# Per-bank handshakes and a one-block-late reduction in the final relation layer

A Trainium2 kernel in raw Bass, reviewed for correctness before it was run.

## The reference

~~~python
import numpy as np
import jax
import jax.numpy as jnp
def _softmax(x, axis=-1):
    return jax.nn.softmax(x, axis=axis)
def _gelu(x):
    return jax.nn.gelu(x, approximate=True)
def _silu(x):
    return jax.nn.silu(x)
def _sigmoid(x):
    return jax.nn.sigmoid(x)
def _layernorm(x, axis=-1, eps=1e-05):
    m = jnp.mean(x, axis=axis, keepdims=True)
    v = jnp.var(x, axis=axis, keepdims=True)
    return (x - m) / jnp.sqrt(v + eps)
def _scatter_add(tgt, idx, src, axis=0):
    return tgt.at[idx].add(src)
def _segment_sum(src, seg, n):
    return jax.ops.segment_sum(src, seg, n)
kernel_name = 'mk_gnn_resnorm_d4_gnn_r16_a645b5'
def setup_inputs(seed: int=0):
    np.random.seed(seed)
    _w = jnp.asarray
    def _rec_inputs():
        import jax
        import jax.numpy as jnp
        _gk = jax.random.key(seed)
        x = -0.0005121 + 1.001 * jax.random.normal(jax.random.fold_in(_gk, 1), (3125, 64), jnp.float32)
        src = jax.random.randint(jax.random.fold_in(_gk, 2), (100000,), 0, 3125, jnp.int32)
        dst = jax.random.randint(jax.random.fold_in(_gk, 3), (100000,), 0, 3125, jnp.int32)
        _o = jnp.argsort(dst, stable=True)
        src = src[_o]
        dst = dst[_o]
        edge_attr_4 = jax.random.uniform(jax.random.fold_in(_gk, 12), (100000, 4), jnp.float32, 0.0, 1)
        edge_type_9 = jax.random.randint(jax.random.fold_in(_gk, 14), (100000,), 0, 9, jnp.int32)
        node_vec = jax.random.uniform(jax.random.fold_in(_gk, 15), (3125,), jnp.float32, 0.0, 31.9963)
        return (x, src, dst, edge_attr_4, edge_type_9, node_vec)
    x, src, dst, edge_attr_4, edge_type_9, node_vec = _rec_inputs()
    def _L0_gnn_setup():
        import jax, jax.numpy as jnp
        import numpy as np
        N = 3125
        E = 50000
        IN = 64
        H = 4
        D = 16
        OH = H * D
        SCALE = float(np.sqrt(IN))
        LN_EPS = 1e-05
        key = jax.random.key(seed)
        ks = jax.random.split(key, 16)
        w = 0.05
        return {'feats': jax.random.normal(ks[0], (N, IN), jnp.float32), 'Wq': jax.random.normal(ks[1], (IN, OH), jnp.float32) * w, 'bq': jnp.zeros((OH,), jnp.float32), 'Wk': jax.random.normal(ks[2], (IN, OH), jnp.float32) * w, 'bk': jnp.zeros((OH,), jnp.float32), 'Wv': jax.random.normal(ks[3], (IN, OH), jnp.float32) * w, 'bv': jnp.zeros((OH,), jnp.float32), 'Wo': jax.random.normal(ks[4], (OH, OH), jnp.float32) * w, 'bo': jnp.zeros((OH,), jnp.float32), 'Wf': jax.random.normal(ks[5], (IN, OH), jnp.float32) * w, 'bf': jnp.zeros((OH,), jnp.float32), 'gamma': jnp.ones((OH,), jnp.float32), 'beta': jnp.zeros((OH,), jnp.float32), 'src': jax.random.randint(ks[6], (E,), 0, N, jnp.int32), 'dst': jax.random.randint(ks[7], (E,), 0, N, jnp.int32)}
    _L0_gnn_all = _L0_gnn_setup()
    _L0_gnn_in = {k: v for k, v in _L0_gnn_all.items() if k in ('Wq', 'bq', 'Wk', 'bk', 'Wv', 'bv', 'Wo', 'bo', 'Wf', 'bf', 'gamma', 'beta')}
    del _L0_gnn_all
    def _L1_gnn_setup():
        import jax, jax.numpy as jnp
        import numpy as np
        N = 3125
        E = 50000
        C = 64
        key = jax.random.key(seed)
        ks = jax.random.split(key, 16)
        s = 0.05
        x = jax.random.normal(ks[0], (N, C), jnp.float32)
        edge_attr = jax.random.uniform(ks[1], (E, 4), dtype=jnp.float32)
        edge_index = jax.random.randint(ks[2], (2, E), 0, N)
        deg_hist = jax.random.uniform(ks[3], (N,), dtype=jnp.float32) * 32.0
        W = jax.random.normal(ks[4], (C, C), jnp.float32) * s
        We = jax.random.normal(ks[5], (3, C), jnp.float32) * s
        be = jnp.zeros((C,), jnp.float32)
        Wpre = jax.random.normal(ks[6], (3 * C, C), jnp.float32) * s
        bpre = jnp.zeros((C,), jnp.float32)
        A_S = 4 * 3
        Wpost = jax.random.normal(ks[7], ((A_S + 1) * C, C), jnp.float32) * s
        bpost = jnp.zeros((C,), jnp.float32)
        Wih = jax.random.normal(ks[8], (C, 3 * C), jnp.float32) * s
        bih = jnp.zeros((3 * C,), jnp.float32)
        Whh = jax.random.normal(ks[9], (C, 3 * C), jnp.float32) * s
        bhh = jnp.zeros((3 * C,), jnp.float32)
        return dict(x=x, edge_attr=edge_attr, deg_hist=deg_hist, W=W, We=We, be=be, Wpre=Wpre, bpre=bpre, Wpost=Wpost, bpost=bpost, Wih=Wih, bih=bih, Whh=Whh, bhh=bhh, edge_index=edge_index)
    _L1_gnn_all = _L1_gnn_setup()
    _L1_gnn_in = {k: v for k, v in _L1_gnn_all.items() if k in ('W', 'We', 'be', 'Wpre', 'bpre', 'Wpost', 'bpost', 'Wih', 'bih', 'Whh', 'bhh')}
    del _L1_gnn_all
    def _L2_gnn_setup():
        import jax, jax.numpy as jnp
        import numpy as np
        N_NODES = 6250
        N_EDGES = 100000
        D_IN, D_HID, D_OUT = (64, 128, 64)
        def _gin_conv(h, src, dst, Wa, ba, Wb, bb, num_nodes):
            agg = jax.ops.segment_sum(h[src], dst, num_segments=num_nodes)
            z = h + agg
            z = jax.nn.relu(z @ Wa + ba)
            return z @ Wb + bb
        key = jax.random.key(seed)
        ks = jax.random.split(key, 12)
        s = lambda d: 1.0 / np.sqrt(d)
        return {'x': jax.random.normal(ks[0], (N_NODES, D_IN), dtype=jnp.float32), 'edge_index': jax.random.randint(ks[1], (2, N_EDGES), 0, N_NODES, dtype=jnp.int64), 'W1a': jax.random.uniform(ks[2], (D_IN, D_HID), jnp.float32, -s(D_IN), s(D_IN)), 'b1a': jnp.zeros((D_HID,), jnp.float32), 'W1b': jax.random.uniform(ks[3], (D_HID, D_HID), jnp.float32, -s(D_HID), s(D_HID)), 'b1b': jnp.zeros((D_HID,), jnp.float32), 'W2a': jax.random.uniform(ks[4], (D_HID, D_HID), jnp.float32, -s(D_HID), s(D_HID)), 'b2a': jnp.zeros((D_HID,), jnp.float32), 'W2b': jax.random.uniform(ks[5], (D_HID, D_HID), jnp.float32, -s(D_HID), s(D_HID)), 'b2b': jnp.zeros((D_HID,), jnp.float32), 'Wlin': jax.random.uniform(ks[6], (D_HID, D_OUT), jnp.float32, -s(D_HID), s(D_HID)), 'blin': jnp.zeros((D_OUT,), jnp.float32)}
    _L2_gnn_all = _L2_gnn_setup()
    _L2_gnn_in = {k: v for k, v in _L2_gnn_all.items() if k in ('W1a', 'b1a', 'W1b', 'b1b', 'W2a', 'b2a', 'W2b', 'b2b', 'Wlin', 'blin')}
    del _L2_gnn_all
    def _L3_gnn_setup():
        import jax, jax.numpy as jnp
        import numpy as np
        N_NODES = 6250
        HIDDEN = 64
        N_REL = 9
        N_LAYERS = 3
        N_EDGES = 62500
        key = jax.random.key(seed)
        k1, k2, k3, k4, k5 = jax.random.split(key, 5)
        edge_index = jax.random.randint(k1, (2, N_EDGES), 0, N_NODES, dtype=jnp.int64)
        edge_type = jax.random.randint(k2, (N_EDGES,), 0, N_REL, dtype=jnp.int64)
        embeddings = jax.random.uniform(k3, (N_NODES, HIDDEN), dtype=jnp.float32)
        weights = jax.random.uniform(k4, (N_LAYERS, 2 * N_REL, HIDDEN, HIDDEN), dtype=jnp.float32)
        biases = jax.random.uniform(k5, (N_LAYERS, 2 * N_REL, HIDDEN), dtype=jnp.float32)
        return {'edge_index': edge_index, 'edge_type': edge_type, 'embeddings': embeddings, 'weights': weights, 'biases': biases}
    _L3_gnn_all = _L3_gnn_setup()
    _L3_gnn_in = {k: v for k, v in _L3_gnn_all.items() if k in ('weights', 'biases')}
    del _L3_gnn_all
    return {'x': x, 'src': src, 'dst': dst, 'edge_attr_4': edge_attr_4, 'edge_type_9': edge_type_9, 'node_vec': node_vec, 'L0_gnn_Wq': _L0_gnn_in['Wq'], 'L0_gnn_bq': _L0_gnn_in['bq'], 'L0_gnn_Wk': _L0_gnn_in['Wk'], 'L0_gnn_bk': _L0_gnn_in['bk'], 'L0_gnn_Wv': _L0_gnn_in['Wv'], 'L0_gnn_bv': _L0_gnn_in['bv'], 'L0_gnn_Wo': _L0_gnn_in['Wo'], 'L0_gnn_bo': _L0_gnn_in['bo'], 'L0_gnn_Wf': _L0_gnn_in['Wf'], 'L0_gnn_bf': _L0_gnn_in['bf'], 'L0_gnn_gamma': _L0_gnn_in['gamma'], 'L0_gnn_beta': _L0_gnn_in['beta'], 'L1_gnn_W': _L1_gnn_in['W'], 'L1_gnn_We': _L1_gnn_in['We'], 'L1_gnn_be': _L1_gnn_in['be'], 'L1_gnn_Wpre': _L1_gnn_in['Wpre'], 'L1_gnn_bpre': _L1_gnn_in['bpre'], 'L1_gnn_Wpost': _L1_gnn_in['Wpost'], 'L1_gnn_bpost': _L1_gnn_in['bpost'], 'L1_gnn_Wih': _L1_gnn_in['Wih'], 'L1_gnn_bih': _L1_gnn_in['bih'], 'L1_gnn_Whh': _L1_gnn_in['Whh'], 'L1_gnn_bhh': _L1_gnn_in['bhh'], 'L2_gnn_W1a': _L2_gnn_in['W1a'], 'L2_gnn_b1a': _L2_gnn_in['b1a'], 'L2_gnn_W1b': _L2_gnn_in['W1b'], 'L2_gnn_b1b': _L2_gnn_in['b1b'], 'L2_gnn_W2a': _L2_gnn_in['W2a'], 'L2_gnn_b2a': _L2_gnn_in['b2a'], 'L2_gnn_W2b': _L2_gnn_in['W2b'], 'L2_gnn_b2b': _L2_gnn_in['b2b'], 'L2_gnn_Wlin': _L2_gnn_in['Wlin'], 'L2_gnn_blin': _L2_gnn_in['blin'], 'L3_gnn_weights': _L3_gnn_in['weights'], 'L3_gnn_biases': _L3_gnn_in['biases']}
def reference(x, src, dst, edge_attr_4, edge_type_9, node_vec, L0_gnn_Wq, L0_gnn_bq, L0_gnn_Wk, L0_gnn_bk, L0_gnn_Wv, L0_gnn_bv, L0_gnn_Wo, L0_gnn_bo, L0_gnn_Wf, L0_gnn_bf, L0_gnn_gamma, L0_gnn_beta, L1_gnn_W, L1_gnn_We, L1_gnn_be, L1_gnn_Wpre, L1_gnn_bpre, L1_gnn_Wpost, L1_gnn_bpost, L1_gnn_Wih, L1_gnn_bih, L1_gnn_Whh, L1_gnn_bhh, L2_gnn_W1a, L2_gnn_b1a, L2_gnn_W1b, L2_gnn_b1b, L2_gnn_W2a, L2_gnn_b2a, L2_gnn_W2b, L2_gnn_b2b, L2_gnn_Wlin, L2_gnn_blin, L3_gnn_weights, L3_gnn_biases):
    import jax
    import jax.numpy as jnp
    def _L0_gnn_ref(feats, Wq, bq, Wk, bk, Wv, bv, Wo, bo, Wf, bf, gamma, beta, src, dst):
        import jax, jax.numpy as jnp
        import numpy as np
        N = 3125
        E = 50000
        IN = 64
        H = 4
        D = 16
        OH = H * D
        SCALE = float(np.sqrt(IN))
        LN_EPS = 1e-05
        n = feats.shape[0]
        q = (feats @ Wq + bq).reshape(n, H, D)
        k = (feats @ Wk + bk).reshape(n, H, D)
        v = (feats @ Wv + bv).reshape(n, H, D)
        score = jnp.sum(k[src] * q[dst], axis=-1)
        score = jnp.exp(jnp.clip(score / SCALE, -5.0, 5.0))
        wv = jax.ops.segment_sum(v[src] * score[..., None], dst, num_segments=n)
        z = jax.ops.segment_sum(score, dst, num_segments=n)
        wv = wv / (z[..., None] + 1.0)
        o = wv.reshape(n, OH) @ Wo + bo
        h = feats @ Wf + bf + o
        mu = jnp.mean(h, axis=-1, keepdims=True)
        var = jnp.var(h, axis=-1, keepdims=True)
        ln = (h - mu) * jax.lax.rsqrt(var + LN_EPS) * gamma + beta
        return h + ln
    def _L1_gnn_ref(x, edge_attr, deg_hist, W, We, be, Wpre, bpre, Wpost, bpost, Wih, bih, Whh, bhh, edge_index):
        import jax, jax.numpy as jnp
        import numpy as np
        N = 3125
        E = 50000
        C = 64
        n_nodes = x.shape[0]
        m = x @ W
        src, dst = (edge_index[0], edge_index[1])
        ew = edge_attr[:, 3:4]
        ea = edge_attr[:, :3] @ We + be
        xi = ew * m[dst]
        xj = ew * m[src]
        ea = ew * ea
        h = jnp.concatenate([xi, xj, ea], axis=-1) @ Wpre + bpre
        ones = jnp.ones((h.shape[0],), h.dtype)
        cnt = jax.ops.segment_sum(ones, dst, num_segments=n_nodes)
        safe = jnp.maximum(cnt, 1.0)[:, None]
        s1 = jax.ops.segment_sum(h, dst, num_segments=n_nodes)
        s2 = jax.ops.segment_sum(h * h, dst, num_segments=n_nodes)
        mean = s1 / safe
        mean_sq = s2 / safe
        std = jnp.sqrt(jax.nn.relu(mean_sq - mean * mean) + 1e-05)
        has = (cnt > 0)[:, None]
        mn = jnp.where(has, jax.ops.segment_min(h, dst, num_segments=n_nodes), 0.0)
        mx = jnp.where(has, jax.ops.segment_max(h, dst, num_segments=n_nodes), 0.0)
        agg = jnp.concatenate([mean, mn, mx, std], axis=-1)
        deg = jnp.maximum(cnt, 1.0)[:, None]
        avg_log = jnp.mean(jnp.log(deg_hist + 1.0))
        logd = jnp.log(deg + 1.0)
        o1 = agg
        o2 = o1 * (logd / avg_log)
        o3 = o2 * (avg_log / logd)
        out = jnp.concatenate([o1, o2, o3], axis=-1)
        out = jnp.concatenate([m, out], axis=-1) @ Wpost + bpost
        gi = out @ Wih + bih
        gh = x @ Whh + bhh
        ir, iz, i_n = jnp.split(gi, 3, axis=-1)
        hr, hz, h_n = jnp.split(gh, 3, axis=-1)
        r = jax.nn.sigmoid(ir + hr)
        z = jax.nn.sigmoid(iz + hz)
        n = jnp.tanh(i_n + r * h_n)
        return (1.0 - z) * n + z * x
    def _L2_gnn_ref(x, edge_index, W1a, b1a, W1b, b1b, W2a, b2a, W2b, b2b, Wlin, blin):
        import jax, jax.numpy as jnp
        import numpy as np
        N_NODES = 6250
        N_EDGES = 100000
        D_IN, D_HID, D_OUT = (64, 128, 64)
        def _gin_conv(h, src, dst, Wa, ba, Wb, bb, num_nodes):
            agg = jax.ops.segment_sum(h[src], dst, num_segments=num_nodes)
            z = h + agg
            z = jax.nn.relu(z @ Wa + ba)
            return z @ Wb + bb
        n = x.shape[0]
        src, dst = (edge_index[0], edge_index[1])
        h = jax.nn.relu(_gin_conv(x, src, dst, W1a, b1a, W1b, b1b, n))
        h = jax.nn.relu(_gin_conv(h, src, dst, W2a, b2a, W2b, b2b, n))
        return h @ Wlin + blin
    def _L3_gnn_ref(edge_index, edge_type, embeddings, weights, biases):
        import jax, jax.numpy as jnp
        import numpy as np
        N_NODES = 6250
        HIDDEN = 64
        N_REL = 9
        N_LAYERS = 3
        N_EDGES = 62500
        N, E = embeddings.shape
        L = weights.shape[0]
        R = weights.shape[1] // 2
        idx0 = edge_index[0]
        idx1 = edge_index[1]
        rel0 = edge_type
        rel1 = edge_type + R
        output = embeddings
        for l in range(L):
            T = jnp.einsum('ne,reo->rno', embeddings, weights[l])
            m0 = T[rel0, idx0] + biases[l][rel0]
            m1 = T[rel1, idx1] + biases[l][rel1]
            m = jnp.concatenate([m0, m1], axis=0)
            d = jnp.concatenate([idx0, idx1], axis=0)
            s = jax.ops.segment_sum(m, d, num_segments=N)
            cnt = jax.ops.segment_sum(jnp.ones((d.shape[0],), m.dtype), d, num_segments=N)
            hidden = jnp.where(cnt[:, None] > 0, s / jnp.maximum(cnt, 1.0)[:, None], 0.0)
            if l + 1 < L:
                hidden = jax.nn.relu(hidden)
            output = hidden
        return output
    edge_index = jnp.stack([src, dst])
    x = _layernorm(x + _L0_gnn_ref(x, L0_gnn_Wq, L0_gnn_bq, L0_gnn_Wk, L0_gnn_bk, L0_gnn_Wv, L0_gnn_bv, L0_gnn_Wo, L0_gnn_bo, L0_gnn_Wf, L0_gnn_bf, L0_gnn_gamma, L0_gnn_beta, src, dst), axis=-1)
    x = _layernorm(x + _L1_gnn_ref(x, edge_attr_4, node_vec, L1_gnn_W, L1_gnn_We, L1_gnn_be, L1_gnn_Wpre, L1_gnn_bpre, L1_gnn_Wpost, L1_gnn_bpost, L1_gnn_Wih, L1_gnn_bih, L1_gnn_Whh, L1_gnn_bhh, edge_index), axis=-1)
    x = _layernorm(x + _L2_gnn_ref(x, edge_index, L2_gnn_W1a, L2_gnn_b1a, L2_gnn_W1b, L2_gnn_b1b, L2_gnn_W2a, L2_gnn_b2a, L2_gnn_W2b, L2_gnn_b2b, L2_gnn_Wlin, L2_gnn_blin), axis=-1)
    x = _layernorm(x + _L3_gnn_ref(edge_index, edge_type_9, x, L3_gnn_weights, L3_gnn_biases), axis=-1)
    return x
_drawn_inputs = setup_inputs
def setup_inputs(seed=0):
    import zlib
    import numpy as np
    out = dict(_drawn_inputs(seed))
    spreads = {'L0_gnn_bq': (0.0, 0.8),
     'L0_gnn_bk': (0.0, 2.0),
     'L0_gnn_bv': (0.0, 0.1),
     'L0_gnn_bo': (0.0, 0.1),
     'L0_gnn_bf': (0.0, 0.1),
     'L0_gnn_gamma': (1.0, 0.2),
     'L0_gnn_beta': (0.0, 0.1),
     'L1_gnn_be': (0.0, 0.8),
     'L1_gnn_bpre': (0.0, 2.0),
     'L1_gnn_bpost': (0.0, 2.0),
     'L1_gnn_bih': (0.0, 0.8),
     'L1_gnn_bhh': (0.0, 0.8),
     'L2_gnn_b1a': (0.0, 2.0),
     'L2_gnn_b1b': (0.0, 0.411),
     'L2_gnn_b2a': (0.0, 2.0),
     'L2_gnn_b2b': (0.0, 2.0),
     'L2_gnn_blin': (0.0, 0.52)}
    factors = {'edge_attr_4': 30.807,
     'node_vec': 8.0,
     'L0_gnn_Wq': 8.0,
     'L0_gnn_Wk': 8.0,
     'L0_gnn_Wv': 4.691,
     'L1_gnn_We': 8.0,
     'L1_gnn_Wpre': 2.78,
     'L1_gnn_Whh': 6.483}
    for name, (base, spread) in spreads.items():
        noise = np.random.default_rng([zlib.crc32(name.encode()), seed]).standard_normal(out[name].shape)
        drawn = base * np.exp(spread * noise) if base else spread * noise
        out[name] = jnp.asarray(drawn.astype(out[name].dtype))
    for name, factor in factors.items():
        out[name] = (out[name] * factor).astype(out[name].dtype)
    return out
~~~

## The kernel before

This version passed the check below.

Parts that the change does not touch are left out, as marked.

~~~python
from contextlib import ExitStack, nullcontext
import concourse.bass as bass
from concourse import mybir
F32 = mybir.dt.float32
BF16 = mybir.dt.bfloat16
I32 = mybir.dt.int32
I16 = mybir.dt.int16
U8 = mybir.dt.uint8
ALU = mybir.AluOpType
ACT = mybir.ActivationFunctionType
X_AXIS = mybir.AxisListType.X
P = 128
N, E, C, R = 3125, 100000, 64, 9
NB = 25
NP = NB * P
NV = N // NB
HEADS, HD = 4, 16
SLOTS = 16
REC = 6
EP, EW = 80, 1250
ROW = 125
NROW = E // ROW
NSTAGE = 2
STEPS = 6400
SP_ = STEPS // P
HI = 25
GW = 512
DIGITS = (0, 3, 8, 11, 16, 19, 22)
BINS = 64
BIG = 1.0e30
EPS = 1e-5
KV = 2 * C + 3
LREC = 8 * SLOTS
GBUF = SLOTS * KV
OWN = 3 * C + 3
GROUPS = [list(range(g, min(g + 4, NB))) for g in range(0, NB, 4)]
PAIRS = [list(range(g, min(g + 2, NB))) for g in range(0, NB, 2)]
def build(nc, a, out):
    dram = lambda name, shape, dt=F32: nc.dram_tensor(name, shape, dt, kind="Internal").ap()
# ... lines 40 to 55 left out
    with ExitStack() as ctx:
        sb = lambda name, shape, dt=F32: ctx.enter_context(nc.sbuf_tensor(name, shape, dt))
        sem = lambda name: ctx.enter_context(nc.semaphore(name))
# ... lines 59 to 87 left out
        G = [at(0, P, SLOTS, KV), at(GBUF, P, SLOTS, KV)]
# ... lines 89 to 226 left out
        tp = ctx.enter_context(nc.psum_tensor("tp", [P, 2, 512], F32))
        mm = ctx.enter_context(nc.psum_tensor("mm", [P, 2, 512], F32))
        l3 = ctx.enter_context(nc.psum_tensor("l3", [P, 3, 512], F32))
        hist = ctx.enter_context(nc.psum_tensor("hist", [P, 512], F32))
# ... lines 231 to 299 left out
        NCONST = 13
        NW = 42
        TP_H1 = 8 * len(GROUPS) + 1
        HALVES = [GROUPS[0:3], GROUPS[3:]]
        W1T = T2[0:C, 1100:1100 + C]
        MM_MLP = [2 + 2 * len(GROUPS) + 3 * len(PAIRS), 2 + 4 * len(GROUPS) + 3 * len(PAIRS)]
        NG = len(GROUPS)
        LAG = 8
# ... lines 308 to 319 left out
        WMAX = 64 * (NB - 1) + 32 + SLOTS
# ... lines 321 to 333 left out
        S = lambda k: small[:, k, :]
        SI = lambda k: smallI[:, k, :]
# ... lines 336 to 340 left out
        def _(sp):
# ... lines 342 to 344 left out
            dst_rows = a["dst"].rearrange("(p n) -> p n", p=EP)
            dma(dst_next[0:EP - 1], dst_rows[1:, 0:1], allow_slow_non_contiguous=True).then_inc(edges_in, 16)
            dma(dst_next[EP - 1:], dst_rows[EP - 1:, EW - 1:]).then_inc(edges_in, 16)
            dma(src_sb, a["src"].rearrange("(p n) -> p n", p=EP)).then_inc(edges_in, 16)
# ... lines 349 to 437 left out
        def _(pool):
# ... lines 439 to 442 left out
            pool.iota(laneI[:], pattern=[[1, P]], base=0, channel_multiplier=0,
                      allow_small_or_imprecise_dtypes=True).then_inc(consts, 1)
            pool.iota(codeI[:], pattern=[[1, NB * R]], base=0, channel_multiplier=0,
                      allow_small_or_imprecise_dtypes=True).then_inc(consts, 1)
            pool.memset(ident[:], 0.0)
            pool.memset(ones[:], 1.0).then_inc(consts, 1)
# ... lines 449 to 490 left out
            pool.iota(colI, pattern=[[1, GW]], base=0, channel_multiplier=0,
                      allow_small_or_imprecise_dtypes=True).then_inc(col_ready, 1)
            pool.wait_ge(w_spread, 1)
            pool.affine_select(out=Wslots[:], in_=Wslots[:], compare_op=ALU.is_ge, fill=0.0, base=0,
# ... lines 495 to 562 left out
        def _(pe):
            ring = {"tp": 0, "mm": 0}
            def transpose_group(aps):
# ... lines 566 to 568 left out
                for j, ap in enumerate(aps):
                    last = pe.transpose(tp[0:ap.shape[1], k % 2, j * P:(j + 1) * P], ap, ident[:])
                last.then_inc(tp_full, 1)
                ring["tp"] = k + 1
            def transpose_all(src, w=None):
# ... lines 574 to 576 left out
            def product_group(parts):
# ... lines 578 to 580 left out
                for rows, cols, terms in parts:
                    for t, (l, r) in enumerate(terms):
                        last = pe.matmul(mm[0:rows, k % 2, cols[0]:cols[1]], l, r,
                                         start=(t == 0), stop=(t == len(terms) - 1))
                last.then_inc(mm_full, 1)
                ring["mm"] = k + 1
            cols = lambda b: slice(b * P, (b + 1) * P)
            pe.wait_ge(consts, NCONST)
            pe.wait_ge(descents_found, 1)
            pe.matmul(l3[:, 2, 0:2], ones[0:EP, :], descents, start=True, stop=True).then_inc(descents_summed, 1)
            pe.wait_ge(unsorted_known, 1)
            flag = pe.value_load(unsorted[0:1, 0:1], min_val=0, max_val=1)
            with pe.If(flag > 0):
                with pe.Fori(0, EW) as i:
                    pe.wait_ge(column_ready, i + 1)
                    pe.matmul(l3[:, 2, 0:P], colF.to_broadcast([P, P]), ident[:], start=True, stop=True).then_inc(
                        column_spread, 1)
            pe.wait_ge(consts, NCONST)
# ... lines 599 to 616 left out
            pe.wait_ge(plan_done, STARTS)
            pe.matmul(l3[0:P - 1, 1, 0:1], ident[:, 1:P], S(START_)[:, 0:1], start=True, stop=True).then_inc(
                plan_sums, 1)
            pe.wait_ge(plan_done, BINNED)
            pe.matmul(l3[:, 2, 0:BINS], triU[:], own_bin[:], start=True, stop=False)
            pe.matmul(l3[:, 2, 0:BINS], ones[:], reach[:, 1:], start=False, stop=True).then_inc(plan_sums, 1)
            pe.wait_ge(plan_done, MAXIMA)
            pe.transpose(l3[0:NB, 0, 0:P], S(BLKMAX_), ident[:]).then_inc(plan_sums, 1)
            pe.wait_ge(plan_done, ROUNDS)
            pe.matmul(l3[:, 1, 0:NB], bcast[:, 0], triI[:], start=True, stop=True)
            pe.matmul(l3[:, 1, NB:2 * NB], bcast[:, 0], triE[:], start=True, stop=True)
            pe.matmul(l3[:, 1, 2 * NB:3 * NB], bcast[:, 1], ident[0:NB, 0:NB], start=True, stop=True).then_inc(
                plan_sums, 1)
            def clear_counts():
                pe.matmul(l3[:, 0, :], zerosb[:, 0:P], zerosb[:], start=True, stop=True)
            def count_slots(hot):
                for j in range(4):
                    last = pe.matmul(l3[:, 0, :], identB[:], hot[:, j], start=False, stop=True, skip_group_check=True)
                return last
            def transpose_counts(done):
                pe.wait_ge(at_ready, done)
                pe.wait_ge(a_copied, done)
                for c in range(GW // P):
                    last = pe.transpose(tp[:, 0, c * P:(c + 1) * P], packed[:, c * P:(c + 1) * P], ident[:])
                last.then_inc(at_full, 1)
            pe.wait_ge(tp_evac, ring["tp"])
            pe.wait_ge(mm_evac, ring["mm"])
            pe.wait_ge(steps_in, 16)
            pe.wait_ge(oh_ready, 1)
            pe.wait_ge(hist_oh, 1)
            pe.matmul(hist[:, 0:NB * R], zerosb[:, 0:P], zerosb[:, 0:NB * R], start=True, stop=True)
            clear_counts()
            def count_types(n, g, u):
                pe.wait_ge(hist_oh, g + 2)
                for j in range(8):
                    last = pe.matmul(hist[:, 0:NB * R], oh_lo[:, u, :, j], oh_hi[n][u][:, :, j],
                                     start=False, stop=True, skip_group_check=True)
                last.then_inc(hist_mm, 1)
            pe.drain().then_inc(at_full, 1)
            pairs = pe.value_load(totI[0:1, 0:1], min_val=HI + 1, max_val=STEPS // 2 - 8)
            def step0(i, u, with_hist):
                if True:
                    word = pe.value_load(stepW[0:1, bass.ds(2 * i + u, 1)], min_val=0, max_val=WMAX)
                    new = word & 32
# ... lines 661 to 672 left out
            with aligned(pe, 0, HI) as i:
                for u in range(2):
                    step0(i, u, True)
            with aligned(pe, HI, pairs) as i:
                for u in range(2):
# ... lines 678 to 685 left out
            for g in GROUPS:
                product_group([(P, (C * j, C * (j + 1)), [(T1[0:C + 1, cols(b)], Wo[:])])
                               for j, b in enumerate(g)])
            pe.wait_ge(mm_evac, ring["mm"])
            for half, done in zip(HALVES, (X1A, X1)):
# ... lines 691 to 694 left out
                for pair in PAIRS:
                    if half[0][0] <= pair[0] <= half[-1][-1]:
                        product_group([(P, (4 * C * j, 4 * C * j + 3 * C), [(T2[0:C + 1, cols(b)], Wabm[:])])
                                       for j, b in enumerate(pair)])
            def step1(i, u, with_hist):
                pe.wait_ge(attrs_in[u], 16 * (i + 1))
                pe.matmul(tp[0:3 * SLOTS, u, 0:P], eam[u].rearrange("p s k -> p (s k)"), ident[:],
                          start=True, stop=True).then_inc(attrsT_full, 1)
                pe.wait_ge(attrsT_ready, 2 * i + u + 1)
                pe.wait_ge(h_ready, 2 * i + u + 1)
                for j in range(2):
                    last = pe.matmul(mm[:, j, :], eaT[u], Wslots[:, 8 * j:8 * j + 8].rearrange("p s c -> p (s c)"),
                                     start=True, stop=True)
                last.then_inc(edge_terms, 1)
                if with_hist:
                    count_types(1, 2 * i + u + 2 * HI, u)
# ... lines 711 to 713 left out
            with aligned(pe, 0, HI) as i:
                for u in range(2):
                    step1(i, u, True)
            with pe.Fori(HI, pairs) as i:
                for u in range(2):
                    step1(i, u, False)
            pe.wait_ge(edges_counted, 1)
            pe.matmul(l3[:, 2, 0:1], ones[:], totF[:, 0:1], start=True, stop=True).then_inc(edges_known, 1)
            pe.wait_ge(sums_done, AGG)
            for h in range(2):
# ... lines 724 to 726 left out
            for g in GROUPS:
                product_group([(P, (P * j, P * (j + 1)),
                                [(aggT[h][:, cols(b)], Wagg[:, h].rearrange("p a c -> p (a c)")) for h in range(2)])
                               for j, b in enumerate(g)])
            pe.wait_ge(sums_done, OUT)
            transpose_all(lambda b: sR[:, b])
            for pair in PAIRS:
                parts = []
                for j, b in enumerate(pair):
                    o = 4 * C * j
                    xb, ob = T2[0:C + 1, cols(b)], T1[0:C + 1, cols(b)]
                    parts += [(P, (o, o + 2 * C), [(xb, Whh[:, 0:2 * C]), (ob, Wih[:, 0:2 * C])]),
                              (P, (o + 2 * C, o + 3 * C), [(ob, Wih[:, 2 * C:])]),
# ... lines 740 to 747 left out
            def conv_terms(c, b, lo, hi):
# ... lines 749 to 751 left out
                for t in range(lo, hi):
                    last = pe.matmul(conv_banks[c][b % len(conv_banks[c])][:, 0:w], atL[n % 5][:, cols(t)],
                                     parts[:, t].rearrange("p k c -> p (k c)"), start=(t == 0), stop=(t == NB - 1))
                if hi == NB:
                    last.then_inc(conv_full, 1)
            span = lambda g: slice(g[0] * P, (g[-1] + 1) * P)
            zT, hTs = {}, {}
# ... lines 759 to 762 left out
            def first_a(gi):
                pe.wait_ge(tp_evac, zT[gi])
                product_group([(P, (0, P * len(GROUPS[gi])), [(W1a[:], T1[0:C, span(GROUPS[gi])])])])
            def first_b(gi):
                pe.wait_ge(mm_evac, MM_MLP[0] + 2 * gi + 1)
                n = len(GROUPS[gi])
                product_group([(P, (0, P * n), [(W1b[:], ring2(0, gi, n))])])
            def first_h(gi):
                pe.wait_ge(mm_evac, MM_MLP[0] + 2 * gi + 2)
                transpose_group([hT[:, cols(b)] for b in GROUPS[gi]])
            def second_z(gi):
                pe.wait_ge(z_done, NG + gi + 1)
                pe.wait_ge(tp_evac, ring["tp"])
                for j, b in enumerate(GROUPS[gi]):
                    last = pe.transpose(tp[:, 0, j * P:(j + 1) * P], h1R[:, b], ident[:])
                last.then_inc(tp_full, 1)
                ring["tp"] += 1
                zT[gi] = ring["tp"]
            def second_a(gi):
                pe.wait_ge(tp_evac, zT[gi])
                n = len(GROUPS[gi])
                product_group([(P, (0, P * n), [(W2a[:], ring2(0, gi, n))])])
            def second_b(gi):
                if gi:
                    pe.wait_ge(x_done, X2 + gi)
                pe.wait_ge(mm_evac, MM_MLP[1] + 3 * gi + 1)
                n = len(GROUPS[gi])
                product_group([(P, (0, P * n), [(W2b[:], ring2(1, gi, n))])])
            def second_lin(gi):
                pe.wait_ge(mm_evac, MM_MLP[1] + 3 * gi + 2)
                n = len(GROUPS[gi])
                h2 = ring2(2, gi, n)
                product_group([(P, (C * j, C * (j + 1)), [(h2[:, cols(j)], Wlin[:]), (ones[0:1, :], rowsB[0:1, 3])])
                               for j in range(n)])
            def third_x(gi):
                pe.wait_ge(x_done, X2 + gi + 1)
                pe.wait_ge(tp_evac, ring["tp"])
                for j, b in enumerate(GROUPS[gi]):
                    last = pe.transpose(tp[0:C, 0, j * P:(j + 1) * P], x1R[:, b], ident[:])
                last.then_inc(tp_full, 1)
                ring["tp"] += 1
                hTs[gi] = ring["tp"]
            def relations(b):
                if b % 4 == 0:
                    pe.wait_ge(tp_evac, hTs[b // 4])
                if b:
                    pe.wait_ge(l3_used, b)
                    pe.wait_ge(l3_usedA, b)
                for j in range(3):
                    last = pe.matmul(rel_banks[j][:, 0:6 * C], T1[0:C + 1, cols(b)],
                                     Wrel[:, 6 * j:6 * j + 6].rearrange("k r n -> k (r n)"), start=True, stop=True)
                last.then_inc(l3_full, 1)
            def layers(conv):
                if conv:
                    pe.wait_ge(parts_ready, 1)
                for b in range(NB):
                    if conv:
                        conv_begin(0, b)
                        conv_terms(0, b, 0, NB)
                    for gi, g in enumerate(GROUPS):
                        if b == g[-1] + 1:
                            first_z(gi)
                        if b == g[-1] + 2:
                            first_a(gi)
                        if b == g[-1] + 3:
                            first_b(gi)
                        if b == g[-1] + 4:
                            first_h(gi)
                head = lambda lo, hi: conv_terms(1, 0, lo, hi) if conv else None
                first_a(NG - 2)
                if conv:
                    conv_begin(1, 0)
                    pe.wait_ge(parts_ready, 2)
                head(0, 4)
                first_z(NG - 1)
                first_b(NG - 2)
                if conv:
                    pe.wait_ge(parts_ready, 3)
                head(4, 8)
                first_a(NG - 1)
                first_h(NG - 2)
                if conv:
                    pe.wait_ge(parts_ready, 4)
                head(8, 12)
                first_b(NG - 1)
                if conv:
                    pe.wait_ge(parts_ready, 5)
                head(12, 16)
                first_h(NG - 1)
                for gi in range(4, NG):
                    if conv:
                        pe.wait_ge(parts_ready, gi + 2)
                    head(GROUPS[gi][0], GROUPS[gi][-1] + 1)
                for s in range(SLOTS3):
                    tail = conv and 0 < s < NB
                    if tail:
                        if s == 1:
# ... lines 860 to 881 left out
            with pe.If(big < 1):
                layers(True)
            ring.update(at_x2)
            with pe.If(big > 0):
                layers(False)
        @block.scalar
        def _(act):
# ... lines 889 to 931 left out
            for j, k in enumerate(("L0_gnn_gamma", "L0_gnn_beta", "L1_gnn_bpre", "L2_gnn_blin")):
                w(rowsB[:, j], row(a[k]).to_broadcast([P, C]))
            w(Wrel[0:C], a["L3_gnn_weights"][2].rearrange("r k n -> k r n"))
            w(Wrel[C:C + 1], a["L3_gnn_biases"][2:3])
            assert n == NW
            copy_all(T1, C)
            copy_transposed(W1T, C, C)
            act.wait_ge(x_in, 32)
# ... lines 940 to 954 left out
            with aligned(act, 0, pairs) as i:
                for u in range(2):
# ... lines 957 to 968 left out
                    for j in range(0, 4, 2):
# ... lines 970 to 972 left out
                        for k in range(2):
                            last = act.activation(onehotA[:, j + k], distance[k], ACT.Relu,
                                                  scale=negdigit[u][:, j + k:j + k + 1],
                                                  bias=digit[u][:, SLOTS - 4 + j + k:SLOTS - 3 + j + k])
                        if j == 0:
                            act.drain()
                    last.then_inc(ohA_ready, 1)
                    with act.If(new > 0):
                        copy_tiles(finished(word))
            act.wait_ge(ohA_summed, 2 * pairs + 1)
            copy_counts(NB)
            copy_tiles(NB)
            copy_all(T1, C)
            def std(lo=0, hi=NB):
                asked()
                act.activation(S(STD_)[:, lo:hi], S(VAR_)[:, lo:hi], ACT.Sqrt, bias=epsb[:], scale=1.0 / C).then_inc(
# ... lines 989 to 1001 left out
            first, second = ((half[0][0], half[-1][-1] + 1) for half in HALVES)
            std(*first)
            std(*first)
            copy_half(HALVES[0])
            for k in range(4):
                take_pair(k)
            std(*second)
            for k in range(4, 6):
                take_pair(k)
            std(*second)
            copy_half(HALVES[1])
            for k in range(6, len(PAIRS)):
# ... lines 1014 to 1024 left out
            def step1(i, u, with_unpack):
                if True:
                    act.wait_ge(attrsT_full, 2 * i + u + 1)
                    act.activation(eaT[u], tp[0:3 * SLOTS, u, 0:P], ACT.Copy).then_inc(attrsT_ready, 1)
                    act.wait_ge(h_ready, 2 * i + u + 2)
                    act.activation(hh[u][:, :, C:2 * C], hh[u][:, :, 0:C], ACT.Square)
                    for dst, bias in ((hmax[u], neg[u]), (hmin[u], pos[u])):
                        for s in range(SLOTS):
                            last = act.activation(dst[:, s], hh[u][:, s, 0:C], ACT.Identity, bias=bias[:, s:s + 1])
                    last.then_inc(hmin_ready, 1)
                if with_unpack:
                    unpack(i)
# ... lines 1037 to 1047 left out
            for h in range(2):
                copy_all(aggT[h], P)
            copy_all(T1, C)
            asked()
            act.activation(gates[:, :, 0:2 * C], gates[:, :, 0:2 * C], ACT.Sigmoid).then_inc(act_r, 1)
            asked()
            act.activation(sR, sR, ACT.Tanh).then_inc(act_r, 1)
            std()
            def relu(gi, k, dst, n, bias):
                act.wait_ge(mm_full, k + 1)
                act.activation(dst, mm[:, k % 2, 0:n], ACT.Relu, bias=bcol[:, bias:bias + 1]).then_inc(mm_evac, 1)
            def first_z(gi):
                g = GROUPS[gi]
                copy_transposed(T1[0:C, g[0] * P:(g[-1] + 1) * P], P * len(g), C)
            def first_a(gi):
                n = len(GROUPS[gi])
                relu(gi, MM_MLP[0] + 2 * gi, ring2(0, gi, n), P * n, 0)
            def first_b(gi):
                g = GROUPS[gi]
                relu(gi, MM_MLP[0] + 2 * gi + 1, hT[:, g[0] * P:(g[-1] + 1) * P], P * len(g), 1)
            def first_h(gi):
                g = GROUPS[gi]
                copy_transposed(h1R[:, g[0]:g[-1] + 1].rearrange("p b c -> p (b c)"), P * len(g), P)
            for gi in range(NG - 2):
                first_z(gi)
                first_a(gi)
                first_b(gi)
                first_h(gi)
            first_z(NG - 2)
            first_a(NG - 2)
            first_z(NG - 1)
            first_b(NG - 2)
            first_a(NG - 1)
            first_h(NG - 2)
            first_b(NG - 1)
            first_h(NG - 1)
            def copy_single(dst, n, width):
                act.wait_ge(tp_full, ring["tp"] + 1)
                act.activation(dst, tp[0:width, 0, 0:n], ACT.Copy).then_inc(tp_evac, 1)
                ring["tp"] += 1
            act.wait_ge(counts_ready, 1)
            for s in range(SLOTS3):
                for gi, g in enumerate(GROUPS):
                    if s == g[-1] + 3:
                        std(g[0], g[-1] + 1)
                for gi, g in enumerate(GROUPS):
                    n = len(g)
                    if s == g[-1] + 2:
                        relu(gi, MM_MLP[1] + 3 * gi + 1, ring2(2, gi, n), P * n, 3)
                    if s == g[-1] + 1:
                        copy_single(ring2(0, gi, n), P * n, P)
                        relu(gi, MM_MLP[1] + 3 * gi, ring2(1, gi, n), P * n, 2)
                    if s == g[-1] + 4:
                        copy_single(T1[0:C, g[0] * P:(g[-1] + 1) * P], P * n, C)
                b = s - LAG
                if b >= 0:
                    act.wait_ge(l3_full, b + 1)
                    if b >= 2:
                        act.wait_ge(prod_summed, b - 1)
                    for k in range(6):
                        r = 12 + k
                        last = act.activation(prodL3[b % 2][:, r * C:(r + 1) * C], rel_banks[2][:, k * C:(k + 1) * C],
                                              ACT.Copy, scale=cntR[:, b].rearrange("p a r -> p (a r)")[:, r:r + 1])
                    last.then_inc(l3_usedA, 1)
                    if b in [g[-1] for g in GROUPS]:
                        std(b // 4 * 4, b + 1)
        @block.vector
        def _(dve):
            ring = {"mm": 0, "q": 0, "stage": 0}
            tt, ts, stt, red_ = dve.tensor_tensor, dve.tensor_scalar, dve.scalar_tensor_tensor, dve.tensor_reduce
            d = dve.drain
            def mm_take(fn):
                k = ring["mm"]
                dve.wait_ge(mm_full, k + 1)
                fn(mm[:, k % 2]).then_inc(mm_evac, 1)
                ring["mm"] = k + 1
            def ask(ins):
                ins.then_inc(act_q, 1)
                ring["q"] += 1
                dve.wait_ge(act_r, ring["q"])
            dve.memset(xN[96:P], 0.0)
            dve.memset(nv[96:P], 0.0)
            dve.memset(T1[C:C + 1], 1.0)
            dve.memset(Wabm[C:C + 1, 0:2 * C], 0.0)
            dve.memset(zerosb[:], 0.0)
            dve.memset(codes[:], 1.0)
            dve.memset(totF[:, 1:2], float(E))
            dve.memset(epsb[:], EPS)
            dve.memset(accT[:], 0.0)
            d().then_inc(pads_clear, 1)
            dve.wait_ge(consts, NCONST)
            dve.tensor_copy(nodeF[:], nodeI[:])
            dve.tensor_copy(slotF[:], slotI[:])
            dve.tensor_copy(gF[:], gI[:])
            ts(relF[:], relI[:], 1.0, None, op0=ALU.add)
            dve.tensor_copy(identB[:], ident[:])
            dve.tensor_copy(binF[:], binI[:])
            dve.wait_ge(edges_in, 96)
            descending = at(18750, EP, EW - 1)
            tt(descending, dst_sb[:, 1:], dst_sb[:, 0:EW - 1], ALU.is_lt)
            tt(descents[:, 1:2], dst_next, dst_sb[:, EW - 1:], ALU.is_lt)
            d()
            red_(descents[:, 0:1], descending, X_AXIS, ALU.add)
            d().then_inc(descents_found, 1)
            def build_records():
                dve.tensor_copy(rec_sb[:, :, 0], src_sb)
                dve.tensor_copy(rec_sb[:, :, 5], typ_sb)
                dve.tensor_copy(rec_sb[:, :, 1:5], attr_sb.bitcast(I32))
# ... lines 1156 to 1428 left out
            def end_step(u):
                dve.reg_mov(before, word[u])
                dve.reg_mov(word[u], ahead[u])
            def begin_loop(L, windows=True):
                dve.reg_mov(before, 0)
                for u in range(2):
# ... lines 1435 to 1472 left out
            def type_hots(n, g, t, u):
                dve.wait_ge(hist_mm, g + 1)
                cols = bass.ds(t, 8)
                tt(oh_lo[:, u], lane_of[n], bm(partB[:, cols], P), ALU.is_equal)
                tt(oh_hi[n][u], code_of[n], bm(codeB[:, cols], NB * R), ALU.is_equal).then_inc(hist_oh, 1)
            def step0(i, u, with_hist):
                blk = step_head(LOOP0, i, u)
# ... lines 1480 to 1500 left out
                for q in range(3):
                    dve.wait_ge(oh_summed, 6 * i + 3 * u + q + 1)
                    for j in range(4):
                        s = 4 * q + j
                        last = ts(onehot[:, (u + q) % 2, j], colI, G[u][:, s, 2 * C:2 * C + 1], digit[u][:, s:s + 1],
                                  op0=ALU.is_equal, op1=ALU.mult)
                    last.then_inc(oh_ready, 1)
                if with_hist:
                    type_hots(0, 2 * i + u, 8 * (2 * i + u), u)
# ... lines 1510 to 1558 left out
            tt(sR.rearrange("p b (h c) -> p b h c", h=HEADS), accV[:, :, 0:C].rearrange("p b (h c) -> p b h c", h=HEADS),
               zp.unsqueeze(3).to_broadcast([P, NB, HEADS, HD]), ALU.mult).then_inc(sums_done, 1)
            dve.memset(T1[C:C + 1], 1.0).then_inc(ones_back, 1)
            own = lambda k: ownR[:, :, k * C:(k + 1) * C]
            for half, done in zip(HALVES, (X1A, X1)):
# ... lines 1564 to 1611 left out
            def step1(i, u, with_hist):
# ... lines 1613 to 1628 left out
                if with_hist:
                    type_hots(1, 2 * i + u + 2 * HI, 8 * (2 * i + u) + 16 * HI, u)
                if with_hist and u == 0:
                    dve.wait_ge(pack_in, 16 * (i + 1))
                    dve.wait_ge(pack_cast, i + 1)
# ... lines 1634 to 1639 left out
            with aligned(dve, 0, HI) as i:
                for u in range(2):
                    step1(i, u, True)
            with dve.Fori(HI, pairs) as i:
                for u in range(2):
# ... lines 1645 to 1676 left out
            dve.wait_ge(at_stored, 16 * (NB + 1))
            dve.memset(T1[C:C + 1], 1.0)
            for g in GROUPS:
                k = ring["mm"]
# ... lines 1681 to 1731 left out
                reset_loop()
            def split(parts, src, rest):
                dve.tensor_copy(parts[:, :, 0], src)
                d()
                tt(rest, src, parts[:, :, 0], ALU.subtract)
                d()
                dve.tensor_copy(parts[:, :, 1], rest)
                d()
                tt(rest, rest, parts[:, :, 1], ALU.subtract)
                d()
                dve.tensor_copy(parts[:, :, 2], rest)
                d().then_inc(parts_ready, 1)
            def conv_sum(c, b, acc, w):
                dve.wait_ge(conv_full, NB * c + b + 1)
                red_(acc[:, b], conv_banks[c][b % len(conv_banks[c])][:, 0:3 * w].rearrange("p (k c) -> p c k", k=3),
                     X_AXIS, ALU.add).then_inc(conv_evac, 1)
            def split_h1(gi):
                g = GROUPS[gi]
                s = slice(g[0], g[-1] + 1)
                dve.wait_ge(tp_evac, TP_H1 - 2 * NG + (2 * gi + 2 if gi < NG - 2 else NG + gi + 1))
                split(parts3[:, s], h1R[:, s], rest3[:, 0:len(g)])
            def count_all():
                dve.wait_ge(cnt_in, 16 * NB)
                dve.tensor_copy(cntR[:, :, 1], accT[:])
                d()
                red_(S(CNTT_), cnts, X_AXIS, ALU.add)
                d()
                ts(S(CNTT_), S(CNTT_), 1.0, None, op0=ALU.max)
                d()
                dve.reciprocal(S(CNTT_), S(CNTT_))
                d()
                tt(cnts, cnts, bc(S(CNTT_), 2 * R), ALU.mult)
                d().then_inc(counts_ready, 1)
            def third_x(gi):
                g = GROUPS[gi]
                s, n, k = slice(g[0], g[-1] + 1), len(g), MM_MLP[1] + 3 * gi + 2
                dve.wait_ge(mm_full, k + 1)
                tt(sR[:, s], xN[:, s], mm[:, k % 2, 0:C * n].rearrange("p (b c) -> p b c", c=C), ALU.add).then_inc(
                    mm_evac, 1)
                d()
                layernorm(x1R, sR, g[0], g[-1] + 1, scr3)
                d().then_inc(x_done, 1)
            def relation_sum(b):
                dve.wait_ge(l3_full, b + 1)
                for j in range(2):
                    last = tt(prodL3[b % 2][:, 6 * C * j:6 * C * (j + 1)].rearrange("p (r c) -> p r c", c=C),
                              rel_banks[j][:, 0:6 * C].rearrange("p (r c) -> p r c", c=C),
                              bc(cnts[:, b, 6 * j:6 * j + 6], C), ALU.mult)
                last.then_inc(l3_used, 1)
                d()
                dve.wait_ge(l3_usedA, b + 1)
                red_(sumL3[:, b], prodL3[b % 2].rearrange("p (r c) -> p c r", c=C), X_AXIS, ALU.add).then_inc(
                    prod_summed, 1)
            def finish(lo, hi):
                d()
                tt(sumL3[:, lo:hi], sumL3[:, lo:hi], x1R[:, lo:hi], ALU.add)
                d()
                layernorm(sumL3, sumL3, lo, hi, scr3)
                d().then_inc(final_done, 1)
            def layers(conv):
                if conv:
                    split(parts2, xN[:], acc2)
                else:
                    sum_loop(LOOP2, G1, acc2, C)
                for b in range(NB):
                    if conv:
                        conv_sum(0, b, acc2, C)
                    for gi, g in enumerate(GROUPS):
                        if b == g[-1]:
                            d()
                            s = slice(g[0], b + 1)
                            tt(sR[:, s], xN[:, s], acc2[:, s], ALU.add)
                            d().then_inc(z_done, 1)
                        if conv and b == g[-1] + 5:
                            split_h1(gi)
                if conv:
                    for gi in range(NG - 2, NG):
                        split_h1(gi)
                else:
                    dve.wait_ge(tp_evac, TP_H1)
                    sum_loop(LOOP3, G3, acc3, 2 * C)
                count_all()
                for s in range(SLOTS3):
                    if conv and s < NB:
                        conv_sum(1, s, acc3, 2 * C)
                    for gi, g in enumerate(GROUPS):
                        if s == g[-1]:
                            d()
                            w = slice(g[0], s + 1)
                            tt(h1R[:, w], h1R[:, w], acc3[:, w], ALU.add)
                            d().then_inc(z_done, 1)
                        if s == g[-1] + 3:
                            third_x(gi)
                    b = s - LAG
                    if b >= 0:
                        relation_sum(b)
                        if b in [g[-1] for g in GROUPS]:
                            finish(b // 4 * 4, b + 1)
            cnts = cntR.rearrange("p b a r -> p b (a r)")
            big = dve.value_load(totI[0:1, 2:3], min_val=0, max_val=1)
            at_x2 = dict(ring)
            with dve.If(big < 1):
                layers(True)
            ring.update(at_x2)
            with dve.If(big > 0):
                layers(False)
INPUTS = ["x", "src", "dst", "edge_attr_4", "edge_type_9", "node_vec",
          *("L0_gnn_" + k for k in ("Wq", "bq", "Wk", "bk", "Wv", "bv", "Wo", "bo", "Wf", "bf", "gamma", "beta")),
          *("L1_gnn_" + k for k in ("W", "We", "be", "Wpre", "bpre", "Wpost", "bpost", "Wih", "bih", "Whh", "bhh")),
          *("L2_gnn_" + k for k in ("W1a", "b1a", "W1b", "b1b", "W2a", "b2a", "W2b", "b2b", "Wlin", "blin")),
          "L3_gnn_weights", "L3_gnn_biases"]
def kernel(**inputs):
    import numpy as np
    import concourse.bacc as bacc
    from concourse import mybir as mb
    from concourse.bass_utils import run_bass_kernel_spmd
    nc = bacc.Bacc("TRN2", target_bir_lowering=False, num_devices=1)
    arrays, args = {}, {}
    for name in INPUTS:
        v = np.ascontiguousarray(inputs[name])
        arrays["in_" + name] = v
        args[name] = nc.dram_tensor("in_" + name, v.shape, mb.dt.from_np(v.dtype), kind="ExternalInput").ap()
    out = nc.dram_tensor("out_0", (N, C), mb.dt.float32, kind="ExternalOutput").ap()
    build(nc, args, out)
    r = run_bass_kernel_spmd(nc, [arrays], core_ids=[0])
    return r.results[0]["out_0"]
~~~

## The change

The relation stage of the last layer handed all three PSUM banks of a block over together, so TensorE waited for both readers before refilling any of them. The new version signals each bank separately, in the order 2, 0, 1, so ScalarE starts on its bank early and each bank has a wait on its own reader. VectorE now multiplies block `b` first and reduces block `b-1` afterwards, so it no longer stalls on ScalarE's share of the current block. The group layernorms and their ScalarE square roots move one block later to match, with a short epilogue for the last block.

~~~diff
--- before.py
+++ after.py
@@ -804,15 +804,16 @@
                 hTs[gi] = ring["tp"]
             def relations(b):
                 if b % 4 == 0:
                     pe.wait_ge(tp_evac, hTs[b // 4])
-                if b:
-                    pe.wait_ge(l3_used, b)
-                    pe.wait_ge(l3_usedA, b)
-                for j in range(3):
-                    last = pe.matmul(rel_banks[j][:, 0:6 * C], T1[0:C + 1, cols(b)],
-                                     Wrel[:, 6 * j:6 * j + 6].rearrange("k r n -> k (r n)"), start=True, stop=True)
-                last.then_inc(l3_full, 1)
+                for j in (2, 0, 1):
+                    if b and j == 2:
+                        pe.wait_ge(l3_usedA, b)
+                    if b and j < 2:
+                        pe.wait_ge(l3_used, 2 * b - 1 + j)
+                    pe.matmul(rel_banks[j][:, 0:6 * C], T1[0:C + 1, cols(b)],
+                              Wrel[:, 6 * j:6 * j + 6].rearrange("k r n -> k (r n)"), start=True, stop=True).then_inc(
+                        l3_full, 1)
             def layers(conv):
                 if conv:
                     pe.wait_ge(parts_ready, 1)
                 for b in range(NB):
@@ -1100,18 +1101,19 @@
                     if s == g[-1] + 4:
                         copy_single(T1[0:C, g[0] * P:(g[-1] + 1) * P], P * n, C)
                 b = s - LAG
                 if b >= 0:
-                    act.wait_ge(l3_full, b + 1)
+                    act.wait_ge(l3_full, 3 * b + 1)
                     if b >= 2:
                         act.wait_ge(prod_summed, b - 1)
                     for k in range(6):
                         r = 12 + k
                         last = act.activation(prodL3[b % 2][:, r * C:(r + 1) * C], rel_banks[2][:, k * C:(k + 1) * C],
                                               ACT.Copy, scale=cntR[:, b].rearrange("p a r -> p (a r)")[:, r:r + 1])
                     last.then_inc(l3_usedA, 1)
-                    if b in [g[-1] for g in GROUPS]:
-                        std(b // 4 * 4, b + 1)
+                    if b - 1 in [g[-1] for g in GROUPS]:
+                        std((b - 1) // 4 * 4, b)
+            std(NB - 1, NB)
         @block.vector
         def _(dve):
             ring = {"mm": 0, "q": 0, "stage": 0}
             tt, ts, stt, red_ = dve.tensor_tensor, dve.tensor_scalar, dve.scalar_tensor_tensor, dve.tensor_reduce
@@ -1770,15 +1772,15 @@
                     mm_evac, 1)
                 d()
                 layernorm(x1R, sR, g[0], g[-1] + 1, scr3)
                 d().then_inc(x_done, 1)
+            def relation_terms(b):
+                for j in range(2):
+                    dve.wait_ge(l3_full, 3 * b + 2 + j)
+                    tt(prodL3[b % 2][:, 6 * C * j:6 * C * (j + 1)].rearrange("p (r c) -> p r c", c=C),
+                       rel_banks[j][:, 0:6 * C].rearrange("p (r c) -> p r c", c=C),
+                       bc(cnts[:, b, 6 * j:6 * j + 6], C), ALU.mult).then_inc(l3_used, 1)
             def relation_sum(b):
-                dve.wait_ge(l3_full, b + 1)
-                for j in range(2):
-                    last = tt(prodL3[b % 2][:, 6 * C * j:6 * C * (j + 1)].rearrange("p (r c) -> p r c", c=C),
-                              rel_banks[j][:, 0:6 * C].rearrange("p (r c) -> p r c", c=C),
-                              bc(cnts[:, b, 6 * j:6 * j + 6], C), ALU.mult)
-                last.then_inc(l3_used, 1)
                 d()
                 dve.wait_ge(l3_usedA, b + 1)
                 red_(sumL3[:, b], prodL3[b % 2].rearrange("p (r c) -> p c r", c=C), X_AXIS, ALU.add).then_inc(
                     prod_summed, 1)
@@ -1823,11 +1825,15 @@
                         if s == g[-1] + 3:
                             third_x(gi)
                     b = s - LAG
                     if b >= 0:
-                        relation_sum(b)
-                        if b in [g[-1] for g in GROUPS]:
-                            finish(b // 4 * 4, b + 1)
+                        relation_terms(b)
+                    if b >= 1:
+                        relation_sum(b - 1)
+                        if b - 1 in [g[-1] for g in GROUPS]:
+                            finish((b - 1) // 4 * 4, b)
+                relation_sum(NB - 1)
+                finish(NB - 1, NB)
             cnts = cntR.rearrange("p b a r -> p b (a r)")
             big = dve.value_load(totI[0:1, 2:3], min_val=0, max_val=1)
             at_x2 = dict(ring)
             with dve.If(big < 1):
~~~

## The check

The check is the build for the chip, then a run in the instruction-level simulator with its race detector on. The run must end, and the outputs must be finite and agree with the reference within bounds. The ways it can end:

A. it passes
B. a data race: two accesses to the same memory (SBUF, PSUM or DRAM) that nothing orders, a PSUM bank conflict among them
C. a semaphore race: a wait that different increments can meet, or an increment or clear that is not ordered with a wait and can change what the wait sees
D. deadlock or hang: instructions wait on each other for ever, whether the build finds the cycle, the simulator stops, or the run times out
E. NaN or inf turns up in an output or on the way
F. wrong values: finite, but they differ from the reference by more than the check allows
G. a read of memory that was never written or still holds another tile's data, or an access out of bounds
H. the build refuses the kernel: no space, an operand or instruction that the hardware rules do not allow, or a check of the builder such as low-precision accumulation
I. the chip stops the program with an error

## The review, before the run

**PSUM banks.** PE fills bank 2, then 0, then 1, raising `l3_full` to 3b+1, 3b+2 and 3b+3. ACT waits `3 * b + 1`. DVE waits `3 * b + 2 + j`. DVE raises `l3_used` to 2b+1 and 2b+2. To refill for block b, PE needs 2(b-1)+1 = 2b-1 for bank 0 and 2b for bank 1, which is what `2 * b - 1 + j` gives. Bank 2 waits `l3_usedA >= b`, meaning ACT has finished b-1. Each semaphore has one incrementing engine, working in order. The highest count is 75. Safe.

**ScalarE's part of `prodL3`.** ACT writes columns 12C to 18C of buffer b%2 after `prod_summed >= b - 1`, so blocks 0..b-2 have been reduced. Block b-2 was the last user of that buffer. Safe.

**Square-root requests.** `third_x` requests fall in slots 6, 10, 14, 18, 22, 26 and 27 on both engines. In-loop `finish` requests fall at b = 4, 8, ..., 24, which is slots 12, 16, ..., 32, again on both engines. Then DVE runs `finish(NB - 1, NB)` against ACT's `std(NB - 1, NB)`. The ranges agree: b=4 gives (0,4) and b=24 gives (20,24). `final_done` still gets seven increments.

**Deadlock.** ACT block b needs the reduction of b-2, which DVE does in slot b-1 before any later request. That reduction needs only ACT work ahead of ACT's block b-1, beyond PE's block b-1. DVE's `finish` in slot b needs ACT after block b, and ACT block b needs nothing later from DVE. No cycle was found.

**RAW on `prodL3`.** `relation_sum(b-1)` opens with `d()`, so the products of b-1 are settled, and `l3_usedA >= b` covers ACT's columns. Safe.

**WAR on `prodL3` inside VectorE: the least trusted place.** Formerly block b's `red_` was followed by the other buffer's two multiplies, then the `d()` in `relation_sum(b+1)`, and only then the rewrite by block b+2. Now the order is: terms(b), `d()`, reduction of b-1, next slot, terms(b+1). Since (b+1)%2 == (b-1)%2, terms(b+1) overwrites the buffer that the reduction has just read. The `d()` precedes the reduction, so it does not separate the two.

With numbers:
- Slot 11 ends with the reduction of block 2 from `prodL3[0]`; block 2 is not a group's last, so no `finish` follows.
- Slot 12 runs `conv_sum(1, 12, ...)`. Neither `s == g[-1]` (11, 15) nor `s == g[-1] + 3` (10, 14) holds, so there is no drain.
- Then terms(4) writes `prodL3[0]`.

Semaphores do not close the gap. terms(4) waits `l3_full >= 14`. PE got there after `l3_usedA >= 4` and `l3_used >= 7`. The `l3_used` count of 7 comes from the first multiply of block 3, ahead of the reduction of block 2. ACT block 3 waited only `prod_summed >= 2`, meaning blocks 0 and 1. The reduction of block 2 raises `prod_summed` to 3, which only ACT block 4 waits for, and bank 0 of block 4 does not depend on that.

Slots 16, 20 and 24 repeat the pattern. So does slot 30, where the convolution is over and terms(22) follows the reduction of block 20.

The Trainium skill's page "VectorE: DVE Perf Modes" warns that back-to-back DVE instructions do not order a read after a write. It does not measure this opposite direction. The kernel's own habit is telling: ACT's one-hot code has `if j == 0: act.drain()` after `distance[k]` is read and apparently before it is rewritten. That drain looks like the same read-then-overwrite guard. Silicon may well get the values right in order, but a detector that demands an ordering edge would report the pair.

**Numerics and shapes.** The operands and reduction order are unchanged. A 384-column fp32 output fits one bank.

Chances: A 29%, B 61%, C 2%, D 4%, E 0.5%, F 2%, G 0.5%, H 0.5%, I 0.5%.

Forecast: B

## The result

The version failed with a data race.

~~~text
RaceCondition: Single-core race (core 0)
WRITE(arena) without proper synchronization with prior op READ(arena) which is DVE instruction #3451, but this WRITE is only synchronized with DVE instructions through #3450.
Prior Instruction I-8912 : DVE TensorReduce wait:S[l3_usedA]>=3 out=[dt.float32@arena_set+23828:[[26600, 128], [1, 64]]] in=[dt.float32@arena_set+14400:[[26600, 128], [1, 64], [64, 18]]] op=AluOpType.add axis=AxisListType.X  update:S[prod_summed]++1
Current Instruction I-8916 : DVE TensorTensor wait:S[l3_full]>=14 out=[dt.float32@arena_set+14400:[[26600, 128], [1, 384]]] in=[dt.float32@l3_set:[[1536, 128], [1, 384]], dt.float32@arena_set+22472:[[26600, 128], [1, 6], [0, 64]]] op=AluOpType.mult  update:S[l3_used]++1
~~~

## The repair

A later version passed the same check. Against the failing version:

~~~diff
--- before.py
+++ after.py
@@ -1768,18 +1768,20 @@
                 g = GROUPS[gi]
                 s, n, k = slice(g[0], g[-1] + 1), len(g), MM_MLP[1] + 3 * gi + 2
                 dve.wait_ge(mm_full, k + 1)
                 tt(sR[:, s], xN[:, s], mm[:, k % 2, 0:C * n].rearrange("p (b c) -> p b c", c=C), ALU.add).then_inc(
                     mm_evac, 1)
                 d()
                 layernorm(x1R, sR, g[0], g[-1] + 1, scr3)
                 d().then_inc(x_done, 1)
             def relation_terms(b):
+                if b >= 2:
+                    dve.wait_ge(prod_summed, b - 1)
                 for j in range(2):
                     dve.wait_ge(l3_full, 3 * b + 2 + j)
                     tt(prodL3[b % 2][:, 6 * C * j:6 * C * (j + 1)].rearrange("p (r c) -> p r c", c=C),
                        rel_banks[j][:, 0:6 * C].rearrange("p (r c) -> p r c", c=C),
                        bc(cnts[:, b, 6 * j:6 * j + 6], C), ALU.mult).then_inc(l3_used, 1)
             def relation_sum(b):
                 d()
                 dve.wait_ge(l3_usedA, b + 1)
                 red_(sumL3[:, b], prodL3[b % 2].rearrange("p (r c) -> p c r", c=C), X_AXIS, ALU.add).then_inc(
~~~

## Why

**The fault.** Two VectorE instructions use the same half of `prodL3`, and nothing beyond program order on the one engine puts the later write after the earlier read. The lines are the new `relation_terms`, whose multiplies write `prodL3[b % 2]` after waiting only on `l3_full`, and the new calling order in `layers`: `relation_terms(b)` first, then `relation_sum(b - 1)`.

**Why the old order was safe.** The old `relation_sum` multiplied, drained with `d()`, and reduced the same block. After the reduction of block b came the multiplies of block b+1 into the other half. Then came the `d()` of block b+1, its reduction, and only then the multiplies of block b+2 into the first half. A drain always stood between a reduction and the rewrite of the half it had read.

**What the change did.** The order became terms(b), `d()`, reduction of b-1, then in the next slot terms(b+1). Blocks b-1 and b+1 share a half. One `d()` of `relation_sum` runs before the reduction of b-1 and the next one only after terms(b+1), so neither separates read from rewrite.

**Reading the message.**
- The prior instruction waits `S[l3_usedA]>=3`. The code writes `b + 1`, so it is the reduction of block 2. It reads `arena_set+14400`.
- The current instruction waits `S[l3_full]>=14`. The code writes `3 * b + 2 + j`, so it is block 4, j = 0. It writes 384 columns from the same address.
- `l3_full` reaches 14 after PE waits `l3_usedA >= 4` and `l3_used >= 7`. The 7 is the first multiply of block 3, which runs before the reduction of block 2. ACT's block 3 waited only `prod_summed >= 2`, which covers blocks 0 and 1.
- So the write is ordered after DVE work up to #3450 and not after the reduction, #3451.

**Why block 4 comes first.** Blocks 2 and 3 have the same shape but are covered by chance. In slot 10 `third_x` runs and drains before terms(2). In slot 11 `s == g[-1]` holds and two `d()` calls run before terms(3). In slot 12 (block 4) neither condition holds, and slot 11 ended with the reduction of block 2 and no `finish`. By the same count slots 16, 20, 28, 30, 31 and 32 are also open. The run stopped at the first report, so those are not run.

**The repair.** In `relation_terms` it adds:

`if b >= 2:` / `dve.wait_ge(prod_summed, b - 1)`

Each reduction raises `prod_summed` by one, so b-1 means blocks 0 to b-2 are reduced. Block b-2 is the last reader of this half. The wait covers both multiplies, and blocks 0 and 1 have no earlier reader in this loop. It is the guard ACT already had: `act.wait_ge(prod_summed, b - 1)`. It cannot hang, because the reduction of block b-2 precedes terms(b) in VectorE's own code, in slot b-1+`LAG`. It is a real ordering on the reader's completion, placed on the buffer that is reused, and it does not merely silence the detector.

**What has nothing to do with it.** The split of `l3_full` and `l3_used` per bank, the 2, 0, 1 order on PE, ACT's shifted `std` calls and the epilogue `finish(NB - 1, NB)` all stay in the passing version unchanged.

**Not settled.** The message does not say what instruction #3450 is. That the write is synchronized through #3450 fits the drain just before the reduction, but the numbers alone do not prove it.

## On a chip

Whether a chip would go wrong is not shown. The Trainium skill's "VectorE: DVE Perf Modes" page measures stale data for an unsynchronised read after a write on VectorE and says its pipeline flush is no data-visibility fence, but it gives no measurement for a write after a read. The earlier instruction's reads may well finish in time, so the run shows only that the checker objects.

## The review in hindsight

The review named the fault and its exact instance. The deciding step was "The `d()` precedes the reduction, so it does not separate the two", followed by checking slot 12 for stray drains and working out that `l3_full >= 14` rests on `l3_used >= 7`. The tool reports the same two instructions: the reduction of block 2 and the first multiply of block 4.

One detail is wrong. "Slots 16, 20 and 24 repeat the pattern" does not hold for slot 24. `GROUPS` ends with the one-block group [24], so `s == g[-1]` is true there and its `d()` calls run before terms(16). The list also leaves out slots 28, 31 and 32, which are open by the same count. Neither affects the forecast.

The remark that the detector would want an ordering edge even if silicon keeps the order was a sound way to choose B over wrong values.

## What to carry to other kernels

When a reduction is moved one trip later than the writes that feed it, list again for each half of a double buffer the last read, the next write, and the drain or wait between them. A drain that stood between them in the old order can end up after the next write. Do not count on drains from neighbouring conditional stages: here they covered blocks 2 and 3, and block 4 raced. Let every writer of the buffer wait on the reader's completion count, also when reader and writer are the same engine, where an explicit drain between the read and the rewrite serves too.
